# A change to a kernel

A Trainium2 kernel in raw Bass. Each change is traced through the code before it is run; then its result is given, and at the end why.

## The inputs

From the reference program:

~~~python
kernel_name = 'mk_metaformer_d1_conv_nchw512_r4_4e329b'
~~~

The reference program's inputs, by name, type and shape:

~~~text
x: float32 [4, 128, 32, 32]
L0_conv_w_scale1: float32 [32, 128, 1, 1]
L0_conv_gn1_g: float32 [32]
L0_conv_gn1_b: float32 [32]
L0_conv_w_cata: float32 [9, 32, 3, 3]
L0_conv_w_catb: float32 [9, 32, 3, 3]
L0_conv_w_catc: float32 [9, 32, 3, 3]
L0_conv_w_catd: float32 [9, 32, 3, 3]
L0_conv_w_scale2: float32 [32, 160, 1, 1]
L0_conv_gn2_g: float32 [32]
L0_conv_gn2_b: float32 [32]
L0_conv_w_scale3: float32 [128, 32, 1, 1]
L0_conv_gn3_g: float32 [128]
L0_conv_gn3_b: float32 [128]
L0_ffn_gate_w: float32 [8, 128]
L0_ffn_w1: float32 [8, 512, 128]
L0_ffn_b1: float32 [8, 512]
L0_ffn_w2: float32 [8, 128, 512]
L0_ffn_b2: float32 [8, 128]
~~~

## The kernel

This version passes the check below. Parts that the changes do not touch are left out, as marked.

~~~python
from contextlib import ExitStack
import concourse.bass as bass
import numpy as np
from concourse import mybir
from concourse.alu_op_type import AluOpType as ALU
ACT = mybir.ActivationFunctionType
F32 = mybir.dt.float32
F16 = mybir.dt.float16
I32 = mybir.dt.int32
U32 = mybir.dt.uint32
AX_X = mybir.AxisListType.X
P = 128
B, C, HH, WW = 4, 128, 32, 32
HW = HH * WW
T = B * HW
CI = 32
KK = 9
DILS = (1, 4, 8, 12)
ND = len(DILS)
PAD = max(DILS)
WP = HH + 2 * PAD
HALF = HW // 2
RH = HH // 2
PT = HW // P
TT = T // P
E, HID = 8, 512
HC = HID // P
NQ = 2 * TT
STEP = 2 * P
NJ = (2 * T + E * (STEP - 1)) // STEP
LN_C_EPS, GN_EPS, LN_T_EPS = 1e-6, 1e-5, 1e-5
SX = 2.0 ** 7
SW = 2.0 ** 8
SF = 2.0 ** 12
COLS = {}
def _cols():
    at = 0
    for name, n in (("gn", 6), ("w1", CI), ("gate", E), ("wcat", KK * ND * KK), ("w2", 5 * CI),
                    ("w3", C), ("ident", P), ("avg", P), ("group", P), ("fold", 4 * KK), ("iota8", E),
                    ("count", NJ), ("row", 1)):
        COLS[name] = (at, at + n)
        at += n
    return at
NS = _cols()
WX = {"w1": (0, HID), "w2": (HID, 2 * HID), "b1": (2 * HID, 2 * HID + HC), "b2": (2 * HID + HC, 2 * HID + HC + 1)}
NWX = WX["b2"][1]
# ... lines 47 to 49 left out
def shape_constants():
    c32 = np.zeros((P, NS - COLS["ident"][0]), np.float32)
    base = COLS["ident"][0]
    def put(name, value, rows=P):
        a, b = COLS[name]
        c32[:rows, a - base:b - base] = value
# ... lines 56 to 64 left out
    put("count", np.arange(1, NJ + 1))
    put("row", np.arange(P)[:, None])
    c16 = np.zeros((P, NC16), np.float16)
    c16[:, 0:P] = np.eye(P)
# ... lines 69 to 77 left out
def build(nc, x, small, c16, experts, out):
    ctx = ExitStack()
    with ctx:
        def sb(name, shape, dt=F32):
            return ctx.enter_context(nc.sbuf_tensor(name, shape, dt))
        def sem(name):
            return ctx.enter_context(nc.semaphore(name))
        X = sb("X", [P, T])
        prm = sb("prm", [P, NS])
        k16 = sb("k16", [P, NC16], F16)
        SCR = sb("SCR", [P, 2 * TT * C + STEP])
        RG = sb("RG", [P, P + E])
        WC1 = sb("WC1", [P, CI])
        WCS = sb("WCS", [P, 2, KK * ND * KK], F16)
        WCB = sb("WCB", [P, KK, ND, P // 2], F16)
        W2B = sb("W2B", [P, 5, P])
        W3Z = sb("W3Z", [P, B, P])
        MV = sb("MV", [P, 4, HW])
        MSQ, VAR, LOG = MV[:, 0, :], MV[:, 1, :], MV[:, 2:4, :]
        Z = sb("Z", [P, HW])
        RX = sb("RX", [P, 2 * WP * WP])
        XD = RX[:, 0:WP * WP].rearrange("p (h w) -> p h w", w=WP)
        XP = [RX[:, (2 + i) * WP * WP // 2:(3 + i) * WP * WP // 2].bitcast(F16).rearrange("p (h w) -> p h w", w=WP)
              for i in range(2)]
        HI = [slice(0, P // 2), slice(P // 2, P)]
        LO = HI[::-1]
        XTL = RX[:, 0:TT * (C + E)].rearrange("p (t n) -> p t n", t=TT)
        st = sb("st", [P, 2, 6])
        aff = sb("aff", [P, 16])
        FE = sb("FE", [P, 2, PT * B * KK])
        mx = sb("mx", [P, ND, PT * B])
        FHL = sb("FHL", [P, ND, PT * B * KK, 2], F16)
        FT = sb("FT", [P, ND, HW], F16)
        PRF = sb("PRF", [P, 8 * HW + STEP])
        PR = PRF[:, 0:8 * HW].rearrange("p (a n) -> p a n", a=8)
        DIRECT = MV[:, 0:2, :]
        SUM1, SUM2, RING, OWN = PR[:, 0:2, :], PR[:, 2:4, :], PR[:, 4:7, :], PR[:, 7, :]
        R3 = PR[:, 0:4, :]
        NROW = C
        XN = SCR[:, TT * C:TT * C + TT * NROW].rearrange("p (t n) -> p t n", n=NROW)
        XSQ = PR[:, 0:T // HW, :].rearrange("p a n -> p (a n)")
        Y2 = Z
        Y3_BANK = (0, 2, 6, 0)
        TOKEN_BANK = (5, 2, 3)
        OHN, RUN = 16, 4
        NRUN = OHN // RUN
        OHR = SCR[:, 0:TT * C].bitcast(F16).rearrange("p (m i r n) -> p m i r n", i=NRUN, r=P, n=RUN)
        OHQ = PR[:, :, :].rearrange("p a n -> p (a n)")[:, 0:3 * TT * NQ].bitcast(F16).rearrange(
            "p (m v i q n) -> p m v i q n", v=3, i=NRUN, q=NQ, n=RUN)
        WIDE = RX[:, TT * (C + E):2 * WP * WP].bitcast(F16)
        IOTA_R = WIDE[:, 0:P * RUN].rearrange("p (r n) -> p r n", n=RUN)
        YIN = SCR[:, 0:2 * TT * C].rearrange("p (j t c) -> p j t c", j=2, c=C)
        CMB = PR[:, 0:2, :].rearrange("p s (i n) -> p s i n", n=C)
        OUT = PR[:, 2:4, :]
# ... lines 132 to 150 left out
        dsti = sb("dsti", [P, 3, NQ], I32)
        gates = sb("gates", [P, 2, TT])
        NR = 8
        NWE = 4
        GX = RX[:, 0:NR * C].rearrange("p (r n) -> p r n", r=NR)
        YS = RX[:, NR * C:2 * NR * C].rearrange("p (r n) -> p r n", r=NR)
        WE = RX[:, 2 * NR * C:2 * NR * C + NWE * NWX].rearrange("p (s n) -> p s n", s=NWE)
        XTA, YTA = SCR, PRF
        GF = MV[:, 2:4, :]
        GY = MV[:, 0, :].rearrange("p (s n) -> p s n", n=C)
        PS = ctx.enter_context(nc.psum_tensor("PS", [P, 8, 512], F32))
        xr = nc.dram_tensor("token_rows", [T, NROW], F32).ap()
        yr = nc.dram_tensor("expert_rows", [2 * T, C], F32).ap()
        def prm_(name):
            a, b = COLS[name]
            return prm[:, a:b]
        def k16_(name):
            a, b = C16[name]
            return k16[:, a:b]
        def bank(i, n=512):
            return PS[:, i, 0:n]
        def banks2(i):
            return PS[:, i:i + 2, :].rearrange("p a n -> p (a n)")
        def tap_view(t, d, k, r0=0, rows=HH):
            oy, ox = PAD + d * (k // 3 - 1) + r0, PAD + d * (k % 3 - 1)
            return t[:, oy:oy + rows, ox:ox + WW]
        def plane(v):
            return v.rearrange("p (h w) -> p h w", w=WW)
        small_in, c16_in = sem("small_in"), sem("c16_in")
        w_in = [sem(f"w_in{w}") for w in range(4)]
        x_in = [sem(f"x_in{b}") for b in range(B)]
        wmean_done = sem("wmean_done")
        wc_ready = sem("wc_ready")
        wcb_ready, w2b_ready, w3z_ready = sem("wcb_ready"), sem("w2b_ready"), sem("w3z_ready")
        zero_done = sem("zero_done")
        xsq_done = sem("xsq_done")
        mean_done, u_done, msq_done = sem("mean_done"), sem("u_done"), sem("msq_done")
        mean2_done, var_done, std_done = sem("mean2_done"), sem("var_done"), sem("std_done")
        gvar_done, gstd_done, gaff_done = sem("gvar_done"), sem("gstd_done"), sem("gaff_done")
        xd_done, xh_done, xl_done = sem("xd_done"), sem("xh_done"), sem("xl_done")
        logit_done, log_done, tlog_done = sem("logit_done"), sem("log_done"), sem("tlog_done")
        fsub_done, fexp_done, fhl_done = sem("fsub_done"), sem("fexp_done"), sem("fhl_done")
        fmax_done, fsum_done, frec_done, fn_done, fhi_done = (sem(n) for n in (
            "fmax_done", "fsum_done", "frec_done", "fn_done", "fhi_done"))
        ft_done, ftc_done = sem("ft_done"), sem("ftc_done")
        fb_done, prod_done, acc_done = sem("fb_done"), sem("prod_done"), sem("acc_done")
        ring_used, own_used = sem("ring_used"), sem("own_used")
        oh_done, ohp_done, wide_done, gscale_done = sem("oh_done"), sem("ohp_done"), sem("wide_done"), sem("gscale_done")
        ln_done = sem("ln_done")
        gn2v_done, gn2s_done, gn2a_done, y2_done = sem("gn2v_done"), sem("gn2s_done"), sem("gn2a_done"), sem("y2_done")
        y3_done, gs_done, gm_done = sem("y3_done"), sem("gs_done"), sem("gm_done")
        gn3v_done, gn3s_done, gn3a_done = sem("gn3v_done"), sem("gn3s_done"), sem("gn3a_done")
        r3_done, x1_done = sem("r3_done"), [sem(f"x1_done{b}") for b in range(B)]
        tok_done, tokc_done = sem("tok_done"), sem("tokc_done")
        tstat_done, tvar_done, tstd_done, taff_done = sem("tstat_done"), sem("tvar_done"), sem("tstd_done"), sem("taff_done")
        xn_done, rows_out = sem("xn_done"), [sem(f"rows_out{b}") for b in range(B)]
        gsub_done, gexp_done = sem("gsub_done"), sem("gexp_done")
        mask_done, rank_done = sem("mask_done"), sem("rank_done")
        scatter_ready = sem("scatter_ready")
        zeros_done, si_done = sem("zeros_done"), sem("si_done")
        qr_done, ohr_done, ohq_done = sem("qr_done"), sem("ohr_done"), sem("ohq_done")
        dest_done, steps_done, pad_done = sem("dest_done"), sem("steps_done"), sem("pad_done")
        gather_ready = sem("gather_ready")
        g_in = [sem(f"g_in{j}") for j in range(8)]
        y_out = [sem(f"y_out{j}") for j in range(8)]
        xt_done, xtc_done, h_done, gelu_done = sem("xt_done"), sem("xtc_done"), sem("h_done"), sem("gelu_done")
        y_done, yt_done, to_done, ys_done = sem("y_done"), sem("yt_done"), sem("to_done"), sem("ys_done")
        y_in = [sem(f"y_in{i}") for i in range(2 * B)]
        comb_done, ot_done, fin_done = sem("comb_done"), sem("ot_done"), sem("fin_done")
        gates_done, gated_done = sem("gates_done"), sem("gated_done")
        dve_step, pool_step = sem("dve_step"), sem("pool_step")
        out_done = [sem(f"out_done{b}") for b in range(B)]
        pool_held = sem("pool_held")
        PLAN = ('SsDssEsss', 'SsDssEsss', 'SsDssEsss', 'SPsPsDsPE')
        NPR = ND * KK
        def of_kind(kinds, n):
            return sum(1 for m in range(n) if PLAN[m // KK][m % KK] in kinds)
        FB_BANK = (2, 3, 4)
        def product_buffer(n):
            d, kind = n // KK, PLAN[n // KK][n % KK]
            return {"S": SUM2[:, d % 2, :], "D": SUM1[:, d % 2, :], "E": OWN, "s": RING[:, of_kind("s", n) % 3, :],
                    "P": DIRECT[:, of_kind("P", n) % 2, :]}[kind]
        TOP = 3
        SOFTMAX_STEPS = (0, 1, 2, 3, 4, 6)
        FILTERS_AT = 2 * TOP + 8
        LOGITS_AT = (8, 9, 9, 10, 11, 12, 12, 13, 14)
        FIRST_FILTERS_AFTER = 5
        ACCUMULATE = []
        for n in range(NPR):
            d, kind = n // KK, PLAN[n // KK][n % KK]
            for h in range(2):
                if kind == "E":
                    ACCUMULATE.append((2 * n + 7 + h, d, "D", h))
                if kind == "P":
                    ACCUMULATE.append((2 * n + 3 + h, d, n, h))
                if n % KK == KK - 1:
                    ACCUMULATE.append((2 * n + h + (14 if d < ND - 1 else 4), d, "S", h))
        ACCUMULATE.sort(key=lambda a: a[0])
        def accumulated(d, what):
            return 2 + [a[1:] for a in ACCUMULATE].index((d, what, 1))
        NPAIR = NQ // 2
        OLAG = 1
        SCATTERS_FROM = 14
        def complete(m):
            if m >= NJ:
                return 2 * T
            return STEP * m - max(min((STEP - 1) * f, STEP * m - 2 * T // E * f) for f in range(E))
        LAST_WRITE = [min(m for m in range(NJ + 1) if complete(m) >= STEP * (k + 1)) for k in range(NPAIR)]
        def turned_out_by(j):
            begun = (j + 3) // 2 if j < NPAIR - 3 else NPAIR // 2 + 3 * (j - NPAIR + 4) // 2
            return min(begun, sum(1 for m in LAST_WRITE if m <= j - OLAG))
        def turned_by(j):
            return min(NPAIR, j + 3 if j >= 0 else 1)
        def part(j, name):
            a, b = WX[name]
            return WE[:, j % NWE, a:b]
        def first_layer(j, c):
            at = (c % 2) * STEP
            return PS[:, 2 + 2 * (j % 2) + c // 2, at:at + STEP]
        IN, OUT_T = PS[:, 0, 0:STEP], PS[:, 1, 0:STEP]
        def second_layer(j):
            return PS[:, 6 + j % 2, 0:STEP]
        def column(engine, j):
            return nc.values_load(ati[0:1, 1, j:j + 1], engines=(engine,), min_val=0, max_val=2 * T - 1,
                                  skip_runtime_bounds_check_because="a step begins at a slot of its expert")
        def load_outputs(engine, b, h):
            t0 = b * PT + h * PT // 2
            engine.dma_start(YIN[:, :, t0:t0 + PT // 2, :].rearrange("p c t n -> p c (t n)"),
                             yr.rearrange("(p c t) n -> p c (t n)", c=2, t=TT)[:, :, t0 * C:(t0 + PT // 2) * C]
                             ).then_inc(y_in[2 * b + h], 16)
        block = ctx.enter_context(nc.Block())
        @block.sync
        def _(sp):
            sp.dma_start(prm[:, :], small).then_inc(small_in, 16)
            for b in (1, 3):
                sp.dma_start(X[:, b * HW:(b + 1) * HW], x[b]).then_inc(x_in[b], 16)
            for b in range(B):
                sp.wait_ge(xn_done, PT * (b + 1))
                sp.dma_start(xr[b * HW:(b + 1) * HW, :].rearrange("(i p) n -> p i n", p=P),
                             XN[:, b * PT:(b + 1) * PT, :]).then_inc(rows_out[b], 16)
            sp.wait_ge(steps_done, 2)
            for j in range(NJ):
                if j >= NWE:
                    sp.wait_ge(yt_done, j - NWE + 1)
                e = nc.values_load(ati[0:1, 0, j:j + 1], engines=(mybir.EngineType.SP,), min_val=0, max_val=E - 1,
                                   skip_runtime_bounds_check_because="a minimum with E - 1 bounds it")
                sp.dma_start(WE[:, j % NWE, :], experts[:, bass.ds(e, 1), :].rearrange("p e n -> p (e n)")
                             ).then_inc(w_in[j % NWE], 16)
            for j in range(NR):
                sp.wait_ge(y_out[j], 16 * ((NQ - 1 - j) // NR + 1))
            for b in range(B):
                load_outputs(sp, b, 0)
            for b in range(B):
                for h in range(2):
                    sp.wait_ge(fin_done, 2 * b + h + 1)
                    sp.dma_start(out[b][:, h * HALF:(h + 1) * HALF],
                                 OUT[:, b % 2, h * HALF:(h + 1) * HALF]).then_inc(out_done[b], 16)
            for b in range(B):
                sp.wait_ge(out_done[b], 32)
        @block.gpsimd
        def _(pool):
            for t in (XD, XP[0], XP[1], WCB, W2B, W3Z):
                ap = t[:, :, :] if len(t.shape) == 3 else t[:, :, :, :].rearrange("p a b c -> p a (b c)")
                nc.gpsimd.memset(ap, 0.0).then_inc(zero_done, 1)
            for d in range(ND):
                for n in range(d * KK, (d + 1) * KK):
                    if PLAN[d][n % KK] == "s":
                        pool.wait_ge(prod_done, 2 * n + 2)
                        if of_kind("s", n) > of_kind("s", d * KK):
                            pool.wait_ge(ring_used, of_kind("s", n))
                        nc.gpsimd.tensor_tensor(SUM2[:, d % 2, :], SUM2[:, d % 2, :], product_buffer(n),
                                                ALU.add).then_inc(ring_used, 1)
            steps = [0]
            def chain(ins):
                steps[0] += 1
                ins.then_inc(pool_step, 1)
                pool.wait_ge(pool_step, steps[0])
            def token_variance(b):
                s = slice(b * PT, (b + 1) * PT)
                me, ve, mo, vo = (st4[:, s, k] for k in (1, 2, 4, 5))
                pool.wait_ge(tstat_done, b + 1)
                chain(nc.gpsimd.tensor_tensor(ts[:, 0, s], me, mo, ALU.subtract))
                chain(nc.gpsimd.tensor_tensor(ts[:, 0, s], ts[:, 0, s], ts[:, 0, s], ALU.mult))
                chain(nc.gpsimd.tensor_scalar(ts[:, 0, s], ts[:, 0, s], C / 4.0, None, ALU.mult))
                chain(nc.gpsimd.tensor_tensor(ts[:, 1, s], ve, vo, ALU.add))
                chain(nc.gpsimd.tensor_tensor(ts[:, 1, s], ts[:, 1, s], ts[:, 0, s], ALU.add))
                nc.gpsimd.tensor_scalar(ts[:, 1, s], ts[:, 1, s], 1.0 / C, LN_T_EPS, ALU.mult,
                                        ALU.add).then_inc(tvar_done, 1)
                chain(nc.gpsimd.tensor_tensor(ts[:, 2, s], me, mo, ALU.add))
                chain(nc.gpsimd.tensor_scalar(ts[:, 2, s], ts[:, 2, s], -0.5, None, ALU.mult))
                pool.wait_ge(tstd_done, b + 1)
                nc.gpsimd.tensor_tensor(nb[:, s], ts[:, 2, s], rN[:, s], ALU.mult).then_inc(taff_done, 1)
            pool.wait_ge(logit_done, ND)
            nc.gpsimd.tensor_copy(IOTA_R, k16_("iota").unsqueeze(2).to_broadcast([P, P, RUN])).then_inc(wide_done, 1)
            s = slice(HW, 2 * HW)
            pool.wait_ge(r3_done, 2)
            nc.gpsimd.tensor_tensor(X[:, s], X[:, s], R3[:, 1, :], ALU.add).then_inc(x1_done[1], 1)
            for b in range(B):
                token_variance(b)
            pool.wait_ge(gsub_done, 1)
            nc.gpsimd.tensor_tensor(gw[:, 2, :], gw[:, 2, :], rN, ALU.mult).then_inc(gscale_done, 1)
            pool.wait_ge(gexp_done, 1)
            nc.gpsimd.tensor_scalar(gw[:, 4, :], gw[:, 3, :], 1.0, None, ALU.add).then_inc(gscale_done, 1)
            pool.wait_ge(gates_done, 1)
            nc.gpsimd.tensor_tensor(gates[:, 1, :], gw[:, 3, :], gates[:, 0, :], ALU.mult).then_inc(gates_done, 1)
            for b in range(B):
                pool.wait_ge(rows_out[b], 16)
            def gather(q):
                if q >= NR and q % 2 == 0:
                    pool.wait_ge(xt_done, (q - NR) // 2 + 1)
                    pool.sem_inc(pool_held, 1)
                nc.gpsimd.indirect_dma_start(GX[:, q % NR, :], None, xr, bass.IndirectOffsetOnAxis(
                    ap=dsti[:, 1, q:q + 1].bitcast(U32), axis=0)).then_inc(g_in[q % NR], 16)
            def scatter(q):
                if q % 2 == 0:
                    pool.wait_ge(ys_done, q // 2 + 1)
                    pool.sem_inc(pool_held, 1)
                nc.gpsimd.indirect_dma_start(yr, bass.IndirectOffsetOnAxis(ap=dsti[:, 2, q:q + 1].bitcast(U32), axis=0),
                                             YS[:, q % NR, :], None).then_inc(y_out[q % NR], 16)
            pool.wait_ge(gather_ready, 1)
            pool.sem_inc(pool_held, 1)
            for q in range(SCATTERS_FROM):
                gather(q)
            pool.wait_ge(scatter_ready, 1)
            pool.sem_inc(pool_held, 1)
            for q in range(SCATTERS_FROM, NQ):
                gather(q)
                if (q - SCATTERS_FROM) % 2 == 1:
                    scatter((q - SCATTERS_FROM) // 2)
            for q in range((NQ - SCATTERS_FROM) // 2, NQ):
                scatter(q)
        @block.scalar
        def _(act):
            steps = [0]
            def inverse_std(out_, var, done):
                steps[0] += 1
                nc.scalar.activation(out_, var, ACT.Ln).then_inc(ln_done, 1)
                act.wait_ge(ln_done, steps[0])
                nc.scalar.activation(out_, out_, ACT.Exp, scale=-0.5).then_inc(done, 1)
            nc.scalar.preload_act_table_set("natural_log_exp_and_others")
            for b in (0, 2):
                act.dma_start(X[:, b * HW:(b + 1) * HW], x[b]).then_inc(x_in[b], 16)
            act.dma_start(k16[:, :], c16).then_inc(c16_in, 16)
            for b in range(B):
                act.wait_ge(x_in[b], 16)
                nc.scalar.activation(XSQ[:, b * HW:(b + 1) * HW], X[:, b * HW:(b + 1) * HW],
                                     ACT.Square).then_inc(xsq_done, 1)
            for h in range(2):
                act.wait_ge(mean_done, h + 1)
                nc.scalar.activation(MSQ[:, h * HALF:(h + 1) * HALF], bank(h), ACT.Square).then_inc(mean2_done, 1)
            for h in range(2):
                act.wait_ge(var_done, h + 1)
                inverse_std(MSQ[:, h * HALF:(h + 1) * HALF], VAR[:, h * HALF:(h + 1) * HALF], std_done)
            act.wait_ge(gvar_done, 1)
            inverse_std(aff[:, 3:4], aff[:, 1:2], gstd_done)
            act.wait_ge(gaff_done, 1)
            act.wait_ge(zero_done, 3)
            inner = (slice(PAD, PAD + HH), slice(PAD, PAD + WW))
            nc.scalar.activation(XD[(slice(None),) + inner], plane(Z[:, :]), ACT.Relu,
                                 bias=aff[:, 5:6], scale=aff[:, 4:5]).then_inc(xd_done, 1)
            r = HI[1]
            nc.scalar.activation(XP[1][(r,) + inner], plane(Z[r, :]), ACT.Relu,
                                 bias=aff[r, 7:8], scale=aff[r, 6:7]).then_inc(xh_done, 1)
            def evacuate_logits(d):
                act.wait_ge(logit_done, d + 1)
                if d >= 2:
                    act.wait_ge(tlog_done, d - 1)
                for h in range(2):
                    nc.scalar.activation(LOG[:, d % 2, h * HALF:(h + 1) * HALF], PS[:, h, :],
                                         ACT.Copy, scale=1.0 / (SX * SW)).then_inc(log_done, 1)
            def exponential(d):
                act.wait_ge(fsub_done, d + 1)
                nc.scalar.activation(FE[:, d % 2, :], FE[:, d % 2, :], ACT.Exp).then_inc(fexp_done, 1)
                act.wait_ge(fn_done, d + 1)
                nc.scalar.activation(FHL[:, d, :, 0], FE[:, d % 2, :], ACT.Copy).then_inc(fhi_done, 1)
            def evacuate_filters(d):
                act.wait_ge(ft_done, d + 1)
                nc.scalar.activation(FT[0:8 * KK, d, :], PS[0:8 * KK, 5, :].bitcast(F16), ACT.Copy).then_inc(ftc_done, 1)
            for d in range(ND):
                evacuate_logits(d)
                exponential(d)
                evacuate_filters(d)
# ... lines 433 to 436 left out
            def relu3(images):
                part = slice(images[0], images[-1] + 1)
                act.wait_ge(gn3v_done, images[-1] + 1)
                inverse_std(mv3[:, 5, part], mv3[:, 4, part], gn3s_done)
                act.wait_ge(gn3a_done, images[-1] + 1)
                for b in images:
                    nc.scalar.activation(R3[:, b, :], banks2(Y3_BANK[b]), ACT.Relu,
                                         bias=mv3[:, 8, b:b + 1], scale=mv3[:, 7, b:b + 1]).then_inc(r3_done, 1)
            def evacuate_tokens(b, groups=range(PT // 2)):
                for g in (b * PT // 2 + i for i in groups):
                    act.wait_ge(tok_done, g + 1)
                    nc.scalar.activation(XTL[:, 2 * g:2 * g + 2, :].rearrange("p a n -> p (a n)"),
                                         PS[:, TOKEN_BANK[g % 3], 0:2 * (C + E)], ACT.Copy).then_inc(tokc_done, 1)
            def token_scale(b):
                act.wait_ge(tvar_done, b + 1)
                inverse_std(gw[:, 0, b * PT:(b + 1) * PT], ts[:, 1, b * PT:(b + 1) * PT], tstd_done)
            def token_norm(b, tiles=range(PT)):
                act.wait_ge(taff_done, b + 1)
                for t in (b * PT + i for i in tiles):
                    nc.scalar.activation(XN[:, t, 0:C], XTL[:, t, 0:C], ACT.Identity, bias=nb[:, t:t + 1],
                                         scale=rN[:, t:t + 1]).then_inc(xn_done, 1)
            relu3((0, 1, 2))
            evacuate_tokens(0)
            relu3((3,))
            evacuate_tokens(1)
            token_scale(0)
            evacuate_tokens(2)
            for i in range(PT // 2):
                evacuate_tokens(3, (i,))
                token_norm(0, (2 * i, 2 * i + 1))
            for b in range(1, B):
                token_scale(b)
                token_norm(b)
            act.wait_ge(gscale_done, 1)
            nc.scalar.activation(gw[:, 3, :], gw[:, 2, :], ACT.Exp).then_inc(gexp_done, 1)
            act.wait_ge(gscale_done, 2)
            nc.scalar.activation(gw[:, 4, :], gw[:, 4, :], ACT.Ln).then_inc(gexp_done, 1)
            act.wait_ge(gexp_done, 2)
            nc.scalar.activation(gates[:, 0, :], gw[:, 4, :], ACT.Exp, scale=-1.0).then_inc(gates_done, 1)
            for m in range(2 * TT // OHN):
                act.wait_ge(oh_done, m + 1)
                nc.scalar.activation(OHQ[:, m, 1, :, :, :], OHQ[:, m, 2, :, :, :], ACT.Copy, scale=prm_("row")).then_inc(ohp_done, 1)
            nc.scalar.preload_act_table_set("gelu_and_others")
            def turned(k):
                act.wait_ge(xt_done, k + 1)
                nc.scalar.activation(XTA[:, k * STEP:(k + 1) * STEP], IN, ACT.Copy).then_inc(xtc_done, 1)
            def gelu(j):
                act.wait_ge(w_in[j % NWE], 16 * (j // NWE + 1))
                act.wait_ge(h_done, j + 1)
                for c in range(HC):
                    last = nc.scalar.activation(GF[:, j % 2, c * STEP:(c + 1) * STEP], first_layer(j, c),
                                                ACT.Gelu, bias=part(j, "b1")[:, c:c + 1])
                last.then_inc(gelu_done, 1)
            act.wait_ge(steps_done, 2)
            for b in range(B):
                act.wait_ge(rows_out[b], 16)
            for k in range(turned_by(-1)):
                turned(k)
            for j in range(NJ):
                gelu(j)
                for k in range(turned_by(j - 1), turned_by(j)):
                    turned(k)
            act.wait_ge(gates_done, 2)
            for j in range(NR):
                act.wait_ge(y_out[j], 16 * ((NQ - 1 - j) // NR + 1))
            for b in range(B):
                load_outputs(act, b, 1)
            for b in range(B):
                for h in range(2):
                    n = 2 * b + h
                    act.wait_ge(y_in[n], 16)
                    if n >= 2:
                        act.wait_ge(comb_done, n - 1)
                    for i in range(PT // 2):
                        t = b * PT + h * PT // 2 + i
                        last = nc.scalar.activation(GY[:, (n % 2) * PT // 2 + i, :], YIN[:, 0, t, :], ACT.Copy,
                                                    scale=gates[:, 0, t:t + 1])
                    last.then_inc(gated_done, 1)
        @block.vector
        def _(dve):
            steps = [0]
            def chain(ins):
                steps[0] += 1
                ins.then_inc(dve_step, 1)
                dve.wait_ge(dve_step, steps[0])
            nc.vector.memset(XTA[:, 2 * T:2 * T + STEP], 0.0).then_inc(pad_done, 1)
            dve.wait_ge(small_in, 16)
            a, g = COLS["w1"][0], COLS["gate"][0]
            nc.vector.tensor_copy(RG[:, 0:P], prm_("ident"))
            dve.wait_ge(wmean_done, 1)
            nc.vector.tensor_tensor(WC1[:, :], prm_("w1"), bank(7, CI), ALU.subtract).then_inc(wc_ready, 1)
            nc.vector.tensor_tensor(RG[:, P:P + E], prm_("gate"), PS[:, 7, CI:CI + E], ALU.subtract).then_inc(wc_ready, 1)
            chain(nc.vector.tensor_scalar(WCS[:, 0, :], prm_("wcat"), SW, None, ALU.mult))
            chain(nc.vector.scalar_tensor_tensor(WCS[:, 1, :], prm_("wcat"), SW, WCS[:, 0, :], ALU.mult, ALU.subtract))
            dve.wait_ge(zero_done, 6)
            for b in range(B):
                rows = slice(b * CI, (b + 1) * CI)
                for s in range(2):
                    o = 2 * KK * s + KK * (b % 2)
                    nc.vector.tensor_copy(WCB[rows, :, :, o:o + KK], WCS[rows, s, :].rearrange(
                        "p (t d k) -> p t d k", t=KK, d=ND)).then_inc(wcb_ready, 1)
                w2 = prm_("w2").rearrange("p (s o) -> p s o", s=5)
                nc.vector.tensor_copy(W2B[rows, 0, b * CI:(b + 1) * CI], w2[rows, 0, :]).then_inc(w2b_ready, 1)
                nc.vector.tensor_scalar(W2B[rows, 1:5, b * CI:(b + 1) * CI], w2[rows, 1:5, :], 1.0 / SF, None,
                                        ALU.mult).then_inc(w2b_ready, 1)
                nc.vector.tensor_copy(W3Z[rows, b, :], prm_("w3")[rows, :]).then_inc(w3z_ready, 1)
            for h in range(2):
                s = slice(h * HALF, (h + 1) * HALF)
                dve.wait_ge(mean2_done, h + 1)
                dve.wait_ge(msq_done, h + 1)
                nc.vector.scalar_tensor_tensor(VAR[:, s], bank(4 + h), LN_C_EPS, MSQ[:, s], ALU.add,
                                               ALU.subtract).then_inc(var_done, 1)
            for h in range(2):
                s = slice(h * HALF, (h + 1) * HALF)
                dve.wait_ge(std_done, h + 1)
                dve.wait_ge(u_done, h + 1)
                chain(nc.vector.tensor_tensor(Z[:, s], bank(2 + h), MSQ[:, s], ALU.mult))
                chain(nc.vector.bn_stats(st[:, h, :], Z[:, s]))
            gn = prm_("gn")
            chain(nc.vector.bn_aggr(aff[:, 0:2], st[:, :, :].rearrange("p a b -> p (a b)")))
            nc.vector.tensor_scalar(aff[:, 1:2], aff[:, 1:2], GN_EPS, None, ALU.add).then_inc(gvar_done, 1)
            dve.wait_ge(gstd_done, 1)
            chain(nc.vector.tensor_tensor(aff[:, 4:5], aff[:, 3:4], gn[:, 0:1], ALU.mult))
            chain(nc.vector.tensor_tensor(aff[:, 5:6], aff[:, 4:5], aff[:, 0:1], ALU.mult))
            chain(nc.vector.tensor_tensor(aff[:, 5:6], gn[:, 1:2], aff[:, 5:6], ALU.subtract))
            nc.vector.tensor_scalar(aff[:, 6:8], aff[:, 4:6], SX, None, ALU.mult).then_inc(gaff_done, 1)
            dve.wait_ge(xd_done, 1)
            inner = (slice(PAD, PAD + HH), slice(PAD, PAD + WW))
            chain(nc.vector.tensor_scalar(XP[0][(HI[0],) + inner], XD[(HI[0],) + inner], SX, None, ALU.mult))
            for i in range(2):
                if i == 1:
# ... lines 568 to 620 left out
            chain(nc.vector.bn_aggr(aff[:, 0:2], st[:, :, :].rearrange("p a b -> p (a b)")))
            nc.vector.tensor_scalar(aff[:, 1:2], aff[:, 1:2], GN_EPS, None, ALU.add).then_inc(gn2v_done, 1)
            dve.wait_ge(gn2s_done, 1)
            chain(nc.vector.tensor_tensor(aff[:, 4:5], aff[:, 3:4], gn[:, 2:3], ALU.mult))
            chain(nc.vector.tensor_tensor(aff[:, 5:6], aff[:, 4:5], aff[:, 0:1], ALU.mult))
            nc.vector.tensor_tensor(aff[:, 5:6], gn[:, 3:4], aff[:, 5:6], ALU.subtract).then_inc(gn2a_done, 1)
            def channel_stats(b):
                dve.wait_ge(y3_done, b + 1)
                for h in range(2):
                    last = nc.vector.bn_stats(st3[:, b, h, :], bank(Y3_BANK[b] + h))
                chain(last)
                chain(nc.vector.bn_aggr(mv3[:, 0:2, b], st3[:, b, :, :].rearrange("p a b -> p (a b)")))
            def channel_squares(a, b):
                m = mv3[:, :, a:b]
                chain(nc.vector.tensor_tensor(m[:, 2, :], m[:, 0, :], m[:, 0, :], ALU.mult))
                nc.vector.tensor_tensor(m[:, 1, :], m[:, 1, :], m[:, 2, :], ALU.add).then_inc(gs_done, b - a)
            def group_norm3(a, b):
                m = mv3[:, :, a:b]
                dve.wait_ge(gm_done, b)
                chain(nc.vector.tensor_copy(m[:, 2:4, :], bank(4, 2 * (b - a)).rearrange("p (v b) -> p v b", v=2)))
                chain(nc.vector.tensor_tensor(m[:, 4, :], m[:, 2, :], m[:, 2, :], ALU.mult))
                nc.vector.scalar_tensor_tensor(m[:, 4, :], m[:, 3, :], GN_EPS, m[:, 4, :], ALU.add,
                                               ALU.subtract).then_inc(gn3v_done, b - a)
                dve.wait_ge(gn3s_done, 1 + (a > 0))
                chain(nc.vector.tensor_scalar(m[:, 7, :], m[:, 5, :], gn[:, 4:5], None, ALU.mult))
                chain(nc.vector.tensor_tensor(m[:, 8, :], m[:, 7, :], m[:, 2, :], ALU.mult))
                nc.vector.tensor_scalar(m[:, 8, :], m[:, 8, :], -1.0, gn[:, 5:6], ALU.mult,
                                        ALU.add).then_inc(gn3a_done, b - a)
            def residual(b):
                s = slice(b * HW, (b + 1) * HW)
                dve.wait_ge(r3_done, b + 1)
                nc.vector.tensor_tensor(X[:, s], X[:, s], R3[:, b, :], ALU.add).then_inc(x1_done[b], 1)
            def token_stats(b):
                for i in range(PT):
                    if i % 2 == 0:
                        dve.wait_ge(tokc_done, (b * PT + i) // 2 + 1)
                    last = nc.vector.bn_stats(st4[:, b * PT + i, :], XTL[:, b * PT + i, 0:C])
                last.then_inc(tstat_done, 1)
# ... lines 659 to 670 left out
            def te(v):
                return v.rearrange("p (t e) -> p t e", e=E)
# ... lines 673 to 679 left out
                def wide(v):
                    return v[:, a:b].unsqueeze(2).to_broadcast([P, n, E])
                def largest(L, top, first, onehot):
                    chain(nc.vector.tensor_reduce(top[:, a:b], L, AX_X, ALU.max))
                    chain(nc.vector.tensor_tensor(eq[:, a:b, :], L, wide(top), ALU.is_equal))
                    chain(nc.vector.scalar_tensor_tensor(code[:, a:b, :], eq[:, a:b, :], -float(E), i8, ALU.mult, ALU.add))
                    chain(nc.vector.tensor_reduce(first[:, a:b], code[:, a:b, :], AX_X, ALU.min))
                    chain(nc.vector.tensor_tensor(onehot[:, a:b, :], code[:, a:b, :], wide(first), ALU.is_equal))
# ... lines 688 to 720 left out
            chain(nc.vector.tensor_copy(si[:, 0, :], slot[:, :]))
            chain(nc.vector.tensor_scalar(si[:, 1, :], si[:, 0, :], 7, None, ALU.arith_shift_right))
            nc.vector.tensor_scalar(si[:, 2, :], si[:, 0, :], P - 1, None, ALU.bitwise_and).then_inc(si_done, 1)
            nc.vector.tensor_copy(q16[:, :], si[:, 1, :]).then_inc(qr_done, 1)
            dve.wait_ge(si_done, 1)
# ... lines 726 to 728 left out
            for m in range(2 * TT // OHN):
                s = slice(m * OHN, (m + 1) * OHN)
                def over(v, k):
                    return v.rearrange("p (i n) -> p i n", n=RUN).unsqueeze(2).to_broadcast([P, NRUN, k, RUN])
                def each(v, k):
                    return v.unsqueeze(1).to_broadcast([P, NRUN, k, RUN])
# ... lines 735 to 738 left out
                nc.vector.tensor_tensor(OHQ[:, m, 0, :, :, :], OHQ[:, m, 2, :, :, :], over(k16_("iota")[:, s], NQ),
                                        ALU.mult).then_inc(ohq_done, 1)
            chain(nc.vector.tensor_scalar(e8i[:, 0, :], size, float(STEP - 1), None, ALU.add))
            chain(nc.vector.tensor_scalar(e8i[:, 1, :], e8i[:, 0, :], 8, None, ALU.arith_shift_right))
            chain(nc.vector.tensor_copy(nst, e8i[:, 1, :]))
            chain(nc.vector.tensor_tensor(held, larger, per_other(nst), ALU.mult))
# ... lines 745 to 752 left out
            wide_step = step.unsqueeze(2).to_broadcast([P, NJ, E])
            chain(nc.vector.tensor_tensor(begun, wide_step, each_step(nfirst), ALU.is_ge))
            chain(nc.vector.tensor_tensor(past, wide_step, each_step(tend), ALU.is_ge))
            dve.wait_ge(dest_done, 1)
            chain(nc.vector.tensor_copy(dst[:, :], PS[:, 4, NQ:2 * NQ]))
            chain(nc.vector.scalar_tensor_tensor(dsti[:, 0, :], bank(4, NQ), float(P), dst[:, :], ALU.mult, ALU.add))
            nc.vector.tensor_scalar(dsti[:, 1, :], dsti[:, 0, :], T - 1, None, ALU.bitwise_and).then_inc(gather_ready, 1)
            nc.vector.scalar_tensor_tensor(dsti[:, 2, :], dst[:, :], float(2 * TT), bank(4, NQ), ALU.mult,
                                           ALU.add).then_inc(scatter_ready, 1)
            chain(nc.vector.tensor_tensor(within, begun, past, ALU.subtract))
            chain(nc.vector.tensor_tensor(begun, within, each_step(prm_("iota8")), ALU.mult))
            chain(nc.vector.tensor_tensor(past, within, each_step(short), ALU.mult))
            chain(nc.vector.tensor_reduce(at[:, 1, :], begun, AX_X, ALU.add))
            chain(nc.vector.tensor_reduce(at[:, 2, :], past, AX_X, ALU.add))
            nc.vector.tensor_copy(ati[:, 0, :], at[:, 1, :]).then_inc(steps_done, 1)
            nc.vector.scalar_tensor_tensor(ati[:, 1, :], step, float(STEP), at[:, 2, :], ALU.mult, ALU.add).then_inc(steps_done, 1)
            def finish(j):
                dve.wait_ge(w_in[j % NWE], 16 * (j // NWE + 1))
                dve.wait_ge(y_done, j + 1)
                if j >= 1:
                    dve.wait_ge(yt_done, j)
                s = column(mybir.EngineType.DVE, j)
                nc.vector.tensor_scalar(YTA[:, bass.ds(s, STEP)], second_layer(j), part(j, "b2"), None,
                                        ALU.add).then_inc(yt_done, 1)
            def turned_out(k):
                s = 2 * k % NR
                dve.wait_ge(to_done, k + 1)
                if 2 * k >= NR:
                    for r in (s, s + 1):
                        dve.wait_ge(y_out[r], 16 * (2 * k // NR))
                nc.vector.tensor_copy(YS[:, s:s + 2, :].rearrange("p r n -> p (r n)"), OUT_T).then_inc(ys_done, 1)
            dve.wait_ge(steps_done, 2)
            for j in range(NJ + OLAG):
                out = range(turned_out_by(j - 1), turned_out_by(j))
                for k in out[:-1]:
                    turned_out(k)
                if j >= OLAG:
                    finish(j - OLAG)
                for k in out[-1:]:
                    turned_out(k)
            for k in range(turned_out_by(NJ + OLAG - 1), NPAIR):
                turned_out(k)
            dve.wait_ge(gates_done, 2)
            for b in range(B + 1):
                if b < B:
                    if b >= 2:
                        dve.wait_ge(ot_done, 2 * (b - 1))
                    for h in range(2):
                        dve.wait_ge(y_in[2 * b + h], 16)
                        dve.wait_ge(gated_done, 2 * b + h + 1)
                        for i in range(PT // 2):
                            t = b * PT + h * PT // 2 + i
                            last = nc.vector.scalar_tensor_tensor(CMB[:, b % 2, h * PT // 2 + i, :], YIN[:, 1, t, :],
                                                                  gates[:, 1, t:t + 1], GY[:, h * PT // 2 + i, :],
                                                                  ALU.mult, ALU.add)
                        last.then_inc(comb_done, 1)
                if b >= 1:
                    c = b - 1
                    if c >= 2:
                        dve.wait_ge(out_done[c - 2], 32)
                    for h in range(2):
                        dve.wait_ge(ot_done, 2 * c + h + 1)
                        nc.vector.tensor_tensor(OUT[:, c % 2, h * HALF:(h + 1) * HALF], bank(2 * (c % 2) + h),
                                                X[:, c * HW + h * HALF:c * HW + (h + 1) * HALF], ALU.add).then_inc(fin_done, 1)
        @block.tensor
        def _(pe):
            pe.wait_ge(small_in, 16)
            nc.tensor.matmul(bank(7, CI + E), prm_("avg"), prm[:, COLS["w1"][0]:COLS["gate"][1]],
                             start=True, stop=True).then_inc(wmean_done, 1)
            def per_image(first_bank, lhs, rhs, done, wait=None):
                for h in range(2):
                    for b in range(B):
                        if wait:
                            wait(b)
                        last = nc.tensor.matmul(PS[b * CI:(b + 1) * CI, first_bank + h, :], lhs,
                                                rhs[:, b * HW + h * HALF:b * HW + (h + 1) * HALF], start=True, stop=True)
                    last.then_inc(done, 1)
            per_image(0, prm_("avg")[:, 0:CI], X, mean_done, lambda b: pe.wait_ge(x_in[b], 16))
            per_image(4, prm_("avg")[:, 0:CI], XSQ, msq_done, lambda b: pe.wait_ge(xsq_done, b + 1))
            pe.wait_ge(wc_ready, 1)
            per_image(2, WC1[:, :], X, u_done)
            def keep_busy(n, b):
                for _ in range(n):
                    nc.tensor.matmul(bank(b), k16_("ident"), k16_("sel")[:, 0:HALF], start=True, stop=True)
            def logits(d, tap):
                if tap == 0 and d >= 1:
                    pe.wait_ge(log_done, 2 * d)
                for h in range(2):
                    for i, t in enumerate(XP):
                        if d == 0 and tap == 0 and h == 0:
                            pe.wait_ge(xl_done, i + 1)
                        last = nc.tensor.matmul(PS[i * (P // 2):(i + 1) * (P // 2), h, :], WCB[:, tap, d, :],
                                                tap_view(t, DILS[d], tap, h * RH, RH), start=(tap == 0), stop=(tap == KK - 1))
                if tap == KK - 1:
                    last.then_inc(logit_done, 1)
            def turn_logits(d, i):
                if i % (PT // 2) == 0:
                    pe.wait_ge(log_done, 2 * d + 1 + (i > 0))
                    if d >= 1:
                        pe.wait_ge(ftc_done, d)
                last = nc.tensor.matmul(PS[:, 5, i * B * KK:(i + 1) * B * KK], LOG[:, d % 2, i * P:(i + 1) * P],
                                        prm_("fold"), start=True, stop=True)
                if i == PT - 1:
                    last.then_inc(tlog_done, 1)
            def turn_filters(d):
                pe.wait_ge(fhl_done, d + 1)
                w = 2 * B * KK
                for i in range(PT):
                    last = nc.tensor.transpose(PS[0:w, 5, i * (P // 2):(i + 1) * (P // 2)].bitcast(F16),
                                               FHL[:, d, :, :].rearrange("p a b -> p (a b)")[:, i * w:(i + 1) * w],
                                               k16_("ident"))
                last.then_inc(ft_done, 1)
            def spread(g):
                n, h = g // 2, g % 2
                d, k = n // KK, n % KK
                if k == 0 and h == 0:
                    pe.wait_ge(ftc_done, d + 1)
                if g >= 3:
                    pe.wait_ge(prod_done, g - 2)
                nc.tensor.matmul(bank(FB_BANK[g % 3]), k16_("sel")[0:8 * KK, k * P:(k + 1) * P],
                                 FT[0:8 * KK, d, h * HALF:(h + 1) * HALF], start=True, stop=True).then_inc(fb_done, 1)
            def accumulate(d, what, h):
                if what == "S":
                    pe.wait_ge(ring_used, of_kind("s", (d + 1) * KK))
                    source = SUM2[:, d % 2, :]
                elif what == "D":
                    pe.wait_ge(own_used, d + 1)
                    source = SUM1[:, d % 2, :]
                else:
                    pe.wait_ge(prod_done, 2 * what + h + 1)
                    source = product_buffer(what)
                nc.tensor.matmul(bank(6 + h), W2B[:, 1 + d, :], source[:, h * HALF:(h + 1) * HALF], start=False,
                                 stop=(d, what, h) == [a[1:] for a in ACCUMULATE if a[3] == h][-1]).then_inc(acc_done, 1)
# ... lines 886 to 917 left out
            def third_conv(b):
                if b == 0:
                    pe.wait_ge(w3z_ready, B)
                    pe.wait_ge(y2_done, 1)
                    pe.wait_ge(prod_done, 2 * NPR)
                if b == 3:
                    pe.wait_ge(r3_done, 1)
                for h in range(2):
                    last = nc.tensor.matmul(bank(Y3_BANK[b] + h), W3Z[:, b, :], Y2[:, h * HALF:(h + 1) * HALF],
                                            start=True, stop=True)
                last.then_inc(y3_done, 1)
            def group_means(a, b):
                pe.wait_ge(gs_done, b)
                nc.tensor.matmul(bank(4, 2 * (b - a)), prm_("group"), mv3[:, 0:2, a:b],
                                 start=True, stop=True).then_inc(gm_done, b - a)
            def tokens(b):
                pe.wait_ge(x1_done[b], 1)
                for g in range(b * PT // 2, (b + 1) * PT // 2):
                    if g == 1:
                        pe.wait_ge(r3_done, 2)
                    if g >= 3:
                        pe.wait_ge(tokc_done, g - 2)
                    for i in range(2):
                        t = 2 * g + i
                        last = nc.tensor.matmul(PS[:, TOKEN_BANK[g % 3], i * (C + E):(i + 1) * (C + E)],
                                                X[:, t * P:(t + 1) * P], RG[:, :], start=True, stop=True)
                    last.then_inc(tok_done, 1)
# ... lines 945 to 955 left out
            nc.tensor.matmul(bank(0, E * TT), k16_("before"), mask16[:, :], start=True, stop=True)
# ... lines 957 to 966 left out
            def turn_in(k):
                if k >= 1:
                    pe.wait_ge(xtc_done, k)
                for i in range(2):
                    q = 2 * k + i
                    pe.wait_ge(g_in[q % NR], 16 * (q // NR + 1))
                    last = nc.tensor.transpose(IN[:, i * P:(i + 1) * P], GX[:, q % NR, :], prm_("ident"))
                last.then_inc(xt_done, 1)
            def hidden(j):
                pe.wait_ge(w_in[j % NWE], 16 * (j // NWE + 1))
                pe.wait_ge(xtc_done, min(j + 1, NPAIR))
                s = column(mybir.EngineType.PE, j)
                for c in range(HC):
                    last = nc.tensor.matmul(first_layer(j, c), part(j, "w1")[:, c * P:(c + 1) * P],
                                            XTA[:, bass.ds(s, STEP)], start=True, stop=True)
                last.then_inc(h_done, 1)
            def output(j):
                pe.wait_ge(gelu_done, j + 1)
                if j >= 2:
                    pe.wait_ge(yt_done, j - 1)
                for c in range(HC):
                    last = nc.tensor.matmul(second_layer(j), part(j, "w2")[:, c * C:(c + 1) * C],
                                            GF[:, j % 2, c * STEP:(c + 1) * STEP], start=(c == 0), stop=(c == HC - 1))
                last.then_inc(y_done, 1)
            def turn_out(k):
                pe.wait_ge(yt_done, LAST_WRITE[k])
                if k >= 1:
                    pe.wait_ge(ys_done, k)
                for i in range(2):
                    q = 2 * k + i
                    last = nc.tensor.transpose(OUT_T[:, i * P:(i + 1) * P], YTA[:, q * P:(q + 1) * P], prm_("ident"))
                last.then_inc(to_done, 1)
            pe.wait_ge(pad_done, 1)
            pe.wait_ge(scatter_ready, 1)
            turn_in(0)
            pe.wait_ge(steps_done, 2)
            for j in range(NJ + OLAG):
                if j < NJ:
                    hidden(j)
                out = range(turned_out_by(j - 1), turned_out_by(j))
                for k in out[:-1]:
                    turn_out(k)
                if j >= OLAG:
                    output(j - OLAG)
                for k in out[-1:]:
                    turn_out(k)
                if j < NJ:
                    for k in range(turned_by(j - 1), turned_by(j)):
                        turn_in(k)
            for k in range(turned_out_by(NJ + OLAG - 1), NPAIR):
                turn_out(k)
            for b in range(B):
                if b >= 2:
                    pe.wait_ge(fin_done, 2 * (b - 1))
                for h in range(2):
                    pe.wait_ge(comb_done, 2 * b + h + 1)
                    for i in range(PT // 2):
                        last = nc.tensor.transpose(PS[:, 2 * (b % 2) + h, i * P:(i + 1) * P],
                                                   CMB[:, b % 2, h * PT // 2 + i, :], prm_("ident"))
                    last.then_inc(ot_done, 1)
def kernel(**inputs):
    import concourse.bacc as _bacc
    from concourse.bass_utils import run_bass_kernel_spmd as _run
    a = {k.replace("L0_", ""): np.asarray(v) for k, v in inputs.items()}
    rep = lambda v: np.tile(v, (B, 1))
    col = lambda v, n: np.tile(v.reshape(-1, 1), (n, 1))
    wcat = np.stack([a[f"conv_w_cat{s}"].reshape(KK, CI, KK).transpose(1, 2, 0) for s in "abcd"], 2)
    c32, c16 = shape_constants()
    small = np.concatenate([
        col(a["conv_gn1_g"], B), col(a["conv_gn1_b"], B), col(a["conv_gn2_g"], B), col(a["conv_gn2_b"], B),
        col(a["conv_gn3_g"], 1), col(a["conv_gn3_b"], 1),
        a["conv_w_scale1"].reshape(CI, C).T, a["ffn_gate_w"].T,
        rep(wcat.reshape(CI, -1)),
        rep(a["conv_w_scale2"].reshape(CI, 5, CI).transpose(2, 1, 0).reshape(CI, -1)),
        rep(a["conv_w_scale3"].reshape(C, CI).T),
        c32], 1)
    arrays = {
        "x": a["x"].reshape(B, C, HW), "small": small, "c16": c16,
        "experts": np.concatenate([
            a["ffn_w1"].transpose(2, 0, 1),
            a["ffn_w2"].reshape(E, C, HC, P).transpose(3, 0, 2, 1).reshape(P, E, HID),
            a["ffn_b1"].reshape(E, HC, P).transpose(2, 0, 1),
            a["ffn_b2"].T.reshape(C, E, 1)], 2),
    }
    arrays = {k: np.ascontiguousarray(v) for k, v in arrays.items()}
    nc = _bacc.Bacc("TRN2", target_bir_lowering=False, num_devices=1)
    aps = {k: nc.dram_tensor(k, v.shape, mybir.dt.from_np(v.dtype), kind="ExternalInput").ap() for k, v in arrays.items()}
    out = nc.dram_tensor("out", [B, C, HW], F32, kind="ExternalOutput").ap()
    build(nc, out=out, **aps)
    r = _run(nc, [arrays], core_ids=[0])
    return r.results[0]["out"].reshape(B, C, HH, WW)
~~~

## The check

Each version is built for the chip and then run in the instruction-level simulator with its race detector on. The run must end, and the outputs must be finite and agree with the reference within bounds. A version can fail by a data race, a semaphore race, a deadlock, NaN or inf, wrong values, a read of memory that it has not written, or a refusal by the build. The simulator fills memory that was never written with NaN and refuses most reads of bytes that still belong to an earlier tile. The race detector takes semaphore waits and drains, with what follows from them, as order. Queue order serves between TensorE's matmuls and transposes, except in the row-tile case below; on another engine it does not order a compute instruction's write after an earlier compute instruction's read, whatever the distance. It also counts as data races, when nothing orders them, two engines on one PSUM bank and 32-partition quadrant, reads included; two matmuls from different row tiles of one tiling mode into one bank and quadrant; and two Pool instructions in which different Q7 cores both read or both write the same 16 partitions, the cores being counted from each operand's start partition. A wait on an engine's compute instruction covers its earlier compute instructions. Most reads of SBUF or PSUM bytes last written under another tensor's name are refused, padding included.

## Change 1, to the kernel above

~~~diff
--- before.py
+++ after.py
@@ -218,6 +218,7 @@
         y_in = [sem(f"y_in{i}") for i in range(2 * B)]
         comb_done, ot_done, fin_done = sem("comb_done"), sem("ot_done"), sem("fin_done")
         gates_done, gated_done = sem("gates_done"), sem("gated_done")
+        comb4_done = sem("comb4_done")
         dve_step, pool_step = sem("dve_step"), sem("pool_step")
         out_done = [sem(f"out_done{b}") for b in range(B)]
         pool_held = sem("pool_held")
@@ -379,6 +380,15 @@
                     scatter((q - SCATTERS_FROM) // 2)
             for q in range((NQ - SCATTERS_FROM) // 2, NQ):
                 scatter(q)
+            for b in range(B):
+                if b >= 2:
+                    pool.wait_ge(ot_done, 2 * (b - 1))
+                for h in range(2):
+                    t, i = b * PT + (h + 1) * PT // 2 - 1, (h + 1) * PT // 2 - 1
+                    pool.wait_ge(y_in[2 * b + h], 16)
+                    chain(nc.gpsimd.tensor_scalar(CMB[:, b % 2, i, :], YIN[:, 1, t, :], gates[:, 1, t:t + 1], None, ALU.mult))
+                    pool.wait_ge(gated_done, 2 * b + h + 1)
+                    nc.gpsimd.tensor_tensor(CMB[:, b % 2, i, :], CMB[:, b % 2, i, :], GY[:, i, :], ALU.add).then_inc(comb4_done, 1)
         @block.scalar
         def _(act):
             steps = [0]
@@ -507,6 +517,7 @@
                     act.wait_ge(y_in[n], 16)
                     if n >= 2:
                         act.wait_ge(comb_done, n - 1)
+                        act.wait_ge(comb4_done, n - 1)
                     for i in range(PT // 2):
                         t = b * PT + h * PT // 2 + i
                         last = nc.scalar.activation(GY[:, (n % 2) * PT // 2 + i, :], YIN[:, 0, t, :], ACT.Copy,
@@ -800,7 +811,7 @@
                     for h in range(2):
                         dve.wait_ge(y_in[2 * b + h], 16)
                         dve.wait_ge(gated_done, 2 * b + h + 1)
-                        for i in range(PT // 2):
+                        for i in range(PT // 2 - 1):
                             t = b * PT + h * PT // 2 + i
                             last = nc.vector.scalar_tensor_tensor(CMB[:, b % 2, h * PT // 2 + i, :], YIN[:, 1, t, :],
                                                                   gates[:, 1, t:t + 1], GY[:, h * PT // 2 + i, :],
@@ -1021,6 +1032,8 @@
                 for h in range(2):
                     pe.wait_ge(comb_done, 2 * b + h + 1)
                     for i in range(PT // 2):
+                        if i == PT // 2 - 1:
+                            pe.wait_ge(comb4_done, 2 * b + h + 1)
                         last = nc.tensor.transpose(PS[:, 2 * (b % 2) + h, i * P:(i + 1) * P],
                                                    CMB[:, b % 2, h * PT // 2 + i, :], prm_("ident"))
                     last.then_inc(ot_done, 1)
~~~

### Trace

1. The diff, hunk by hunk.
   - Semaphores: `comb4_done` is added.
   - Pool: after the last `scatter`, a loop over 4 images and 2 halves multiplies one tile of `YIN[:, 1]` by `gates[:, 1]` into `CMB`. It then adds `GY` in place and increments `comb4_done`.
   - ScalarE: for n >= 2, a second wait on `comb4_done` at n - 1 before `GY` is overwritten.
   - VectorE: the combine loop runs 3 tiles per half instead of 4.
   - TensorE: before the transpose of the fourth tile, a wait on `comb4_done` at 2b+h+1.

2. Indices. PT = 8 and PT // 2 = 4.
   - On Pool, `t, i = b * PT + (h + 1) * PT // 2 - 1, (h + 1) * PT // 2 - 1`. At b=0: h=0 gives t=3, i=3 and h=1 gives t=7, i=7. At b=2, h=0, t=19 and i=3. At b=3, h=1, t=31 and i=7.
   - VectorE now writes `CMB[:, b % 2, h * PT // 2 + i, :]` for i = 0..2, so slots 0-2 and 4-6. Pool writes 3 and 7. All eight slots are written once, and the two engines' bytes are disjoint.
   - ScalarE writes `GY[:, (n % 2) * PT // 2 + i, :]` with n % 2 = h. Its fourth tile is slot 3 or 7, holding tile t = 8b+3 or 8b+7. This matches Pool's `GY[:, i, :]`.

3. Legality. `CMB`, `YIN`, `gates` and `GY` are SBUF views, so Pool touches no PSUM. The pointer scalar `gates[:, 1, t:t + 1]` is [128, 1] fp32. A tile is [128, 128] fp32 on partitions 0-127, so every Q7 core keeps its own 16 partitions. One more semaphore brings the count to about 137, below the 256 on the core, of which some are reserved. No SBUF is added.

4. Arithmetic. VectorE had `ALU.mult` then `ALU.add` in one fp32 instruction. Pool does the multiply, stores fp32, then adds in fp32. The values agree to rounding at worst. Between the two, `chain(...)` increments `pool_step` and waits for the running count. `steps[0]` continues from `token_variance`, and every `pool_step` increment goes through `chain`, so the wait is met by this instruction only.

5. Is `YIN[:, 1, t, :]` there before the multiply? SP's `load_outputs(sp, b, 0)` brings t = 8b..8b+3 and signals `y_in[2b]`. ScalarE's h=1 load brings 8b+4..8b+7 and signals `y_in[2b+1]`. Tile 8b+3 is in the first and 8b+7 in the second. `pool.wait_ge(y_in[2 * b + h], 16)` asks for the full 16, and each of these semaphores carries one DMA. Closed.

6. Is `GY` there before the add? `pool.wait_ge(gated_done, 2 * b + h + 1)` stands before the add. ScalarE increments once per n = 2b+h on the last tile. For n=0 Pool waits for 1, for n=5 it waits for 6, for n=7 it waits for 8. Closed.

7. Can ScalarE overwrite `GY` while Pool still reads it? For n=2, slots 0-3 are rewritten after `comb_done` >= 1 and `comb4_done` >= 1, the latter coming from Pool's add for n=0. For n=5 both waits are 4, which is n=3's add, the last reader of slots 4-7. For n=7 they are 6, meaning n=5. VectorE's shortened loop still increments on its last instruction (i=2), which covers i=0 and 1.

8. `CMB` reuse. It is PR[:, 0:2] and shares bytes with `YTA`, `OHQ` and `R3[:, 0:2]`.
   - `YTA`: Pool's first write follows `y_in[0]`. SP issues that load after every `y_out` is full. The scatters follow all `ys_done`, which follow all `to_done`, so TensorE has finished every read of `YTA`. NJ = (8192 + 2040) // 256 = 39. At m=38, `complete` is 9728 - 1785 = 7943, below 8192, so `LAST_WRITE[31]` = 39. The last `turn_out` therefore follows all 39 `finish` writes.
   - Pool itself read `R3[:, 1, :]` in the residual for image 1. This is a write after a read on one queue, which queue order does not settle. The add increments `x1_done[1]`, TensorE waits on it in `tokens(1)`, and Pool later waits on `xt_done` and `ys_done`, which follow. That supplies the order.
   - Across images: at b=2 Pool waits `ot_done` >= 2, which is both halves of image 0. At b=3 it waits 4, which is image 1. These are the last readers of the same `b % 2` plane.

9. TensorE's reads. For b=0, h=0 it waits `comb_done` >= 1, transposes tiles 0-2, then waits `comb4_done` >= 1 before tile 3. At b=3, h=1 both values are 8. Pool makes exactly 8 increments.

10. `gates[:, 1, t:t+1]` on Pool. The bytes were written by Pool's own `nc.gpsimd.tensor_tensor(gates[:, 1, :], gw[:, 3, :], gates[:, 0, :], ALU.mult).then_inc(gates_done, 1)`. ScalarE and VectorE both wait `gates_done` at 2 before reading gates, while Pool never does. Is the first multiply, at b=0, h=0, ordered after that write?
    - The first multiply waits only `y_in[0]`. Its load is SP's, and SP has no `gates_done` wait. The `gated_done` wait, which would carry ScalarE's `gates_done` >= 2, comes only before the add.
    - The remaining path runs through Pool itself. The 64 gathers and 64 scatters were issued by Pool after the gate multiply, and `y_out`, then `y_in[0]`, follow their completion. Their descriptors are generated on Q7 cores and pushed through the same queue.
    - The hazard is a read after a write on one queue, not a write after a read. In Pool's case each Q7 core handles the same 16 partitions in both instructions and takes its instructions in turn, which the Trainium skill's GPSIMD page describes. It warns about stale bytes when another core wrote the partitions, and that is not so here. 128 DMA instructions and several cross-engine waits lie between.
    - Whether the detector counts a Pool-issued DMA's completion as covering earlier Pool compute is not stated. The rule given for queue order excludes a write after an earlier read, which this is not. This stays as a residual risk.
    - From the second iteration the path is explicit: the previous `gated_done` wait carries ScalarE's `act.wait_ge(gates_done, 2)`.

11. Deadlock. Pool's n=0 pair needs `y_in[0]` and `gated_done` 1, neither of which needs `comb4_done`. ScalarE at n=2 needs `comb4_done` 1 and Pool has it. ScalarE at n=4 needs 3, and Pool's third add needs `gated_done` 3, from n=2. Pool at b=2 needs `ot_done` 2, which needs `comb4_done` 2 from b=0, and TensorE has no `fin_done` wait there. TensorE at b=2 needs `fin_done` 2, met from image 0's outputs. No cycle. The new loop follows all scatters in Pool's queue, so it holds no Pool DMA back.

12. Weighing. The indices, waits and reuse all close. The riskiest new access is Pool's first read of `gates[:, 1, 3:4]`, which has no direct `gates_done` wait. It rests on same-core program order at long distance and on the chain from the scatters through `y_out` to `pool.wait_ge(y_in[2 * b + h], 16)`. The forecast is a pass, with a data race on that read as the alternative.

Verdict before the run: it passes the check (chance of passing: 72 in 100).

### Result

The version failed with a data race.

~~~text
RaceCondition: Single-core race (core 0)
READ(gates) without proper synchronization with prior op WRITE(gates) which is Pool instruction #73, but this READ is only synchronized with Pool instructions through #72.
Prior Instruction I-591 :  PL TensorTensor wait:S[gates_done]>=1 out=[dt.float32@gates_set+32:[[64, 128], [1, 32]]] in=[dt.float32@gw_set+96:[[288, 128], [1, 32]], dt.float32@gates_set:[[64, 128], [1, 32]]] op=AluOpType.mult  update:S[gates_done]++1
Current Instruction I-1105 :  PL TensorScalarPtr wait:S[y_in0]>=16 out=[dt.float32@PRF_set+384:[[8448, 128], [1, 128]]] in=[dt.float32@SCR_set+4480:[[8448, 128], [1, 128]], dt.float32@gates_set+35:[[64, 128], [1, 1]]] op0=AluOpType.mult reverse0=False op1=AluOpType.bypass reverse1=False apply_transpose=False is_tensor_scalar_addr=False is_scalar_tensor_tensor=False is_tensor_tensor_scan=False negate_second_output=False  update:S[pool_step]++1
~~~

## Trying a fix

Step 10 found it. Pool instruction #73 writes `gates[:, 1, :]`, offset +32; I-1105 reads `gates[:, 1, 3:4]`, +35, with `y_in0` reaching only #72. Pool needs `gates_done` >= 2 before its combine loop, as ScalarE and VectorE have; one wait covers every multiply.

~~~diff
--- before.py
+++ after.py
@@ -381,4 +381,5 @@
             for q in range((NQ - SCATTERS_FROM) // 2, NQ):
                 scatter(q)
+            pool.wait_ge(gates_done, 2)
             for b in range(B):
                 if b >= 2:
~~~

`gates_done` gets one increment from ScalarE and one from Pool's gate multiply, so 2 means that multiply has completed, and nothing increments it later. Both happen before the gathers, so the wait cannot deadlock. No semaphore or memory is added. The remaining risk is a race that the first report hid, in Pool's reads of `YIN` and `GY` or its writes to `CMB`; the printed waits order all of these, so a pass is likely. Chance of passing: 93 in 100.

The patched version passed the check.

The pass confirms that ordering Pool's first read of `gates[:, 1, :]` after its own write cures the race, and that the check finds no second fault behind it; the patched version was not run on a chip. The patch keeps the whole change. The first multiply may still run before the `gated_done` wait, so that overlap stays.

## Why change 1 failed

The rule that decides the case comes from the check's text and the message: on Pool, program order alone does not order a read after an earlier write. Before the change VectorE did all the multiplies by `gates[:, 1]`, behind `dve.wait_ge(gates_done, 2)`.

On a chip harm is unlikely. Both instructions start at partition 0, so each core reads what it wrote itself, with 128 DMA issues between.

The trace in hindsight. Step 10 reached the very access and the missing wait, then let them go. It assumed that the rule "does not order a write after an earlier read" leaves a read after a write on one queue ordered, and that the completion of Pool-issued DMAs might cover earlier Pool compute. The check's text takes waits and drains as order and grants queue order only between TensorE instructions.

The printed code pointed the same way: Pool's own `chain` follows each dependent step with `pool.wait_ge(pool_step, steps[0])`.

Step 12 then said that the waits all close, which is false for this read. It rested the pass on same-core program order, which the check does not count, and on the route through `y_out`, which does not carry the completion of the gate multiply. The one wait added in the patched version supplies it. Step 10's remark on later iterations is right: ScalarE's `act.wait_ge(gates_done, 2)` reaches Pool through `gated_done`. The recounts of `NJ` = 39, 7943 and `LAST_WRITE[31]` = 39 in step 8 hold.

To carry over. When work moves onto Pool, or onto any other engine, look for a wait or a drain that orders it after the completion of every earlier write that it reads, including, on any engine but TensorE, values that the engine computed itself. DMAs that Pool issued in between do not supply that path in this check.
